# A change to a kernel

A Trainium2 kernel in Tile for eight cores. Each change is traced through the code before it is run; then its result is given, and at the end why.

## The inputs

From the reference program:

~~~python
kernel_name = 'mk_adj_resnorm_d2_adj_r2_614c04'
~~~

The reference program's inputs, by name, type and shape, before any split over the cores:

~~~text
x: bfloat16 [8, 1024, 128]
adj: bfloat16 [1024, 1024]
L0_gnn_Theta1: bfloat16 [640, 128]
L0_gnn_bias: bfloat16 [128]
L1_gnn_W: bfloat16 [128, 128]
L1_gnn_a_src: bfloat16 [128, 1]
L1_gnn_a_dst: bfloat16 [128, 1]
~~~

## The kernel

This version passes the check below.

~~~python
import concourse.bass as bass
import concourse.tile as tile
from concourse import mybir
from concourse.masks import make_identity
F32 = mybir.dt.float32
BF = mybir.dt.bfloat16
ALU = mybir.AluOpType
ACT = mybir.ActivationFunctionType
ENG = mybir.EngineType
P = 128
T = 8
N = 1024
PARTS = [(0, 3), (3, 6), (6, 8)]
ACT_S = [(5, 7), (1, 3, 5, 7), (1, 3, 5, 7)]
def input_shard_spec():
    return {"x": (("core_a", "core_b", "hbm"), None, None)}
def kernel(tc, ins, outs):
    nc = tc.nc
    x, adj = ins["x"], ins["adj"]
    theta, bias = ins["L0_gnn_Theta1"], ins["L0_gnn_bias"]
    W, a_src, a_dst = ins["L1_gnn_W"], ins["L1_gnn_a_src"], ins["L1_gnn_a_dst"]
    out = outs[0]
    mm = nc.tensor.matmul
    with (
        tc.tile_pool(name="c", bufs=1) as c,
        tc.tile_pool(name="w", bufs=3) as wk,
        tc.tile_pool(name="pt", bufs=2, space=bass.MemoryType.PSUM) as pt,
        tc.tile_pool(name="pm", bufs=5, space=bass.MemoryType.PSUM) as pm,
        tc.tile_pool(name="pd", bufs=1, space=bass.MemoryType.PSUM) as pd,
        tc.manual_schedule(engines={ENG.PE, ENG.DVE, ENG.Activation}),
    ):
        xn = c.tile([P, T, P], BF, name="xn")
        nc.sync.dma_start(out=xn[:], in_=x[0].rearrange("(p t) f -> p t f", t=T))
        th = c.tile([P, 5, P], BF, name="th")
        nc.sync.dma_start(out=th[:], in_=theta[:, :].rearrange("(k f) o -> f k o", f=P))
        A = [c.tile([P, N], BF, name=f"A{t}") for t in range(T)]
        adjv = adj[:, :].rearrange("(p t) w -> p t w", t=T)
        for t in range(T):
            nc.sync.dma_start(out=A[t][:], in_=adjv[:, t, :])
        Wt = c.tile([P, P], BF, name="Wt")
        nc.scalar.dma_start(out=Wt[:], in_=W[:, :])
        av = c.tile([P, 2], BF, name="av")
        nc.scalar.dma_start(out=av[:, 0:1], in_=a_src[:, :])
        nc.scalar.dma_start(out=av[:, 1:2], in_=a_dst[:, :])
        nc.scalar.preload_act_table_set("natural_log_exp_and_others")
        warm = c.tile([P, 512], BF, name="warm")
        nc.vector.memset(warm[:], 0.0)
        brow = c.tile([P, 4, P], BF, name="brow")
        nc.vector.memset(brow[:], 0.0)
        onr = c.tile([P, P], BF, name="onr")
        nc.vector.memset(onr[:], 0.0)
        nc.vector.memset(onr[0:1, :], 1.0)
        eps = c.tile([P, 1], F32, name="eps")
        nc.vector.memset(eps[:], 1e-5)
        ident = c.tile([P, P], BF, name="ident")
        make_identity(nc, ident[:])
        nid = c.tile([P, P], BF, name="nid")
        nc.gpsimd.tensor_scalar(nid[:], ident[:], -1.0, None, ALU.mult)
        cm = c.tile([P, P], BF, name="cm")
        nc.gpsimd.tensor_scalar(cm[:], ident[:], -1.0 / P, None, ALU.add)
        nc.gpsimd.dma_start(out=brow[0:1, :, :], in_=bias[:].unsqueeze(0).unsqueeze(0).to_broadcast([1, 4, P]))
        wps = pd.tile([P, 512], F32, name="wps", tag="d")
        def keep_warm(n):
            for _ in range(n):
                mm(wps[:], lhsT=warm[:, 0:P], rhs=warm[:], start=True, stop=True)
        keep_warm(5)
        t24 = c.tile([P, P], F32, name="t24")
        thA = c.tile([P, P], BF, name="thA")
        thB = c.tile([P, P], BF, name="thB")
        thC = c.tile([P, P], BF, name="thC")
        nc.gpsimd.tensor_add(thB[:], th[:, 1, :], th[:, 3, :])
        xT = c.tile([P, T, P], BF, name="xT")
        u = c.tile([P, T, P], BF, name="u")
        y = c.tile([P, T, P], BF, name="y")
        u_ps = [pt.tile([P, 4, P], F32, name=f"u_ps{h}", tag="t") for h in range(2)]
        mk = [c.tile([P, N], BF, name=f"mk{t}") for t in range(T)]
        mT = c.tile([P, T, T, P], BF, name="mT")
        def strided(tl, t):
            return tl[:].rearrange("p (q s) -> p q s", s=T)[:, :, t]
        def mask_tile(t):
            nc.vector.tensor_scalar(mk[t][:], A[t][:], 0.0, None, ALU.is_gt)
            nc.vector.tensor_tensor(strided(mk[t], t), strided(A[t], t), nid[:], ALU.is_gt)
        def mask_transpose(t):
            m_ps = pt.tile([P, T, P], BF, name="m_ps", tag="t")
            for s in range(T):
                nc.tensor.transpose(m_ps[:, s, :], strided(mk[t], s), ident[:])
            if t in (5, 7):
                nc.vector.tensor_copy(mT[:, :, t, :], m_ps[:])
            else:
                nc.scalar.copy(mT[:, :, t, :], m_ps[:])
        def strided_mm(h, s_, ps, rhs):
            for k in range(4):
                mm(ps[h][:, k, :], lhsT=strided(A[s_], h * 4 + k), rhs=rhs[:, s_, :], start=False, stop=(s_ == T - 1), skip_group_check=True)
        for h in range(2):
            hs = slice(h * 4, h * 4 + 4)
            xT_ps = pm.tile([P, 4, P], BF, name="xT_ps", tag="m")
            for k in range(4):
                nc.tensor.transpose(xT_ps[:, k, :], xn[:, h * 4 + k, :], ident[:])
            if h == 0:
                nc.scalar.copy(xT[:, hs, :], xT_ps[:])
            else:
                nc.vector.tensor_copy(xT[:, hs, :], xT_ps[:])
        nc.vector.tensor_add(t24[:], th[:, 2, :], th[:, 4, :])
        nc.vector.tensor_scalar(thC[:], t24[:], 2.0, None, ALU.mult)
        nc.gpsimd.tensor_sub(thA[:], th[:, 0, :], t24[:])
        y_ps = [pm.tile([P, 4, P], F32, name=f"y_ps{h}", tag="m") for h in range(2)]
        z_ps = [pm.tile([P, 4, P], F32, name=f"z_ps{h}", tag="m") for h in range(2)]
        Wx = c.tile([P, P], BF, name="Wx")
        wT = c.tile([P, P], BF, name="wT")
        wa = c.tile([P, 2], BF, name="wa")
        wp = pm.tile([P, 2, P], F32, name="wp", tag="m")
        keep_warm(1)
        mm(wp[:, 0, :], lhsT=cm[:], rhs=Wt[:], start=True, stop=True)
        mm(wp[:, 1, :], lhsT=Wt[:], rhs=cm[:], start=True, stop=True)
        keep_warm(1)
        for h in range(2):
            hs = slice(h * 4, h * 4 + 4)
            for k in range(4):
                mm(u_ps[h][:, k, :], lhsT=xT[:, h * 4 + k, :], rhs=thC[:], start=(k == 0), stop=True, skip_group_check=True)
            if h == 0:
                nc.scalar.copy(u[:, hs, :], u_ps[h][:])
            else:
                nc.vector.tensor_copy(u[:, hs, :], u_ps[h][:])
        for k in range(T):
            mm(y_ps[k // 4][:, k % 4, :], lhsT=xT[:, k, :], rhs=thB[:], start=(k % 4 == 0), stop=False, skip_group_check=True)
        nc.scalar.copy(wT[:], wp[:, 1, :])
        nc.scalar.copy(Wx[:], wp[:, 0, :])
        for h in range(2):
            mm(z_ps[h][:], lhsT=onr[:], rhs=brow[:], start=True, stop=False, skip_group_check=True)
        def hop1(s_):
            strided_mm(0, s_, y_ps, u)
            strided_mm(1, s_, y_ps, u)
        def zinit(h):
            for k in range(4):
                mm(z_ps[h][:, k, :], lhsT=xT[:, h * 4 + k, :], rhs=thA[:], start=False, stop=False, skip_group_check=True)
        for s in range(T):
            hop1(s)
            mask_tile(s)
            if s == 1:
                zinit(0)
                zinit(1)
            if s == 2:
                wa_ps = pt.tile([P, 2], F32, name="wa_ps", tag="t")
                mm(wa_ps[:], lhsT=wT[:], rhs=av[:], start=True, stop=True)
                nc.vector.tensor_copy(wa[:], wa_ps[:])
            if 3 <= s < 7:
                mask_transpose(s - 3)
        nc.scalar.copy(y[:, 0:4, :], y_ps[0][:])
        nc.vector.tensor_copy(y[:, 4:8, :], y_ps[1][:])
        mask_transpose(4)
        r = c.tile([P, T, P], BF, name="r")
        rT = c.tile([P, T, P], BF, name="rT")
        xp = c.tile([P, T, P], BF, name="xp")
        R = c.tile([P, T, P], BF, name="R")
        dR = c.tile([P, T, P], BF, name="dR")
        hv = c.tile([P, T, P + 1], BF, name="hv")
        chv = c.tile([P, T, P + 1], BF, name="chv")
        q = c.tile([P, T], F32, name="q")
        v = c.tile([P, T], F32, name="v")
        vr = c.tile([P, T], F32, name="vr")
        cq = c.tile([P, T], F32, name="cq")
        nb = c.tile([P, T], F32, name="nb")
        rs = c.tile([P, T], F32, name="rs")
        Rc = c.tile([P, T], BF, name="Rc")
        Rf = c.tile([P, T], F32, name="Rf")
        ee = c.tile([P, T, 2], F32, name="ee")
        def hop2(h, s0, s1):
            for s in range(s0, s1):
                for k in range(4):
                    mm(z_ps[h][:, k, :], lhsT=strided(A[s], h * 4 + k), rhs=y[:, s, :], start=False, stop=(s == T - 1), skip_group_check=True)
        def stats(src, nt, rs_ap):
            st = wk.tile([P, nt, 6], F32, name="st", tag="st")
            mv = wk.tile([P, nt, 2], F32, name="mv", tag="mv")
            for k in range(nt):
                nc.vector.bn_stats(st[:, k, :], src(k))
            for k in range(nt):
                nc.vector.bn_aggr(mv[:, k, :], st[:, k, :])
            nc.scalar.activation(rs_ap, mv[:, :, 1], ACT.Ln, bias=eps[:])
            nc.scalar.activation(rs_ap, rs_ap, ACT.Exp, scale=-0.5)
            return mv
        def ln1_r(h):
            hs = slice(h * 4, h * 4 + 4)
            nc.vector.scalar_tensor_tensor(r[:, hs, :], z_ps[h][:], 0.0, xn[:, hs, :], ALU.max, ALU.add)
        def ln1_a(h):
            hs = slice(h * 4, h * 4 + 4)
            tp = pt.tile([P, 4, P], BF, name="tp", tag="t")
            for k in range(4):
                nc.tensor.transpose(tp[:, k, :], r[:, h * 4 + k, :], ident[:])
            nc.scalar.copy(rT[:, hs, :], tp[:])
            stats(lambda k: r[:, h * 4 + k, :], 4, rs[:, hs])
        e_ps, h_ps = {}, {}
        def ln1_e(h):
            e_ps[h] = pt.tile([P, 4, 2], F32, name="e_ps", tag="t")
            for k in range(4):
                mm(e_ps[h][:, k, :], lhsT=rT[:, h * 4 + k, :], rhs=wa[:], start=True, stop=True)
            h_ps[h] = pm.tile([P, 4, P], F32, name="h_ps", tag="m")
            for k in range(4):
                mm(h_ps[h][:, k, :], lhsT=rT[:, h * 4 + k, :], rhs=Wx[:], start=True, stop=True)
        def ln1_ee(h):
            hs = slice(h * 4, h * 4 + 4)
            nc.vector.tensor_tensor(ee[:, hs, :], e_ps[h][:], rs[:, hs].unsqueeze(2).to_broadcast([P, 4, 2]), ALU.mult)
            nc.scalar.activation(Rc[:, hs], ee[:, hs, 0], ACT.Exp, scale=0.8)
            nc.scalar.activation(v[:, hs], ee[:, hs, 1], ACT.Exp)
            nc.scalar.activation(q[:, hs], ee[:, hs, 1], ACT.Exp, scale=-0.8)
        def ln1_R(h):
            hs = slice(h * 4, h * 4 + 4)
            R_ps = pm.tile([P, 4, P], F32, name="R_ps", tag="m")
            for k in range(4):
                mm(R_ps[:, k, :], lhsT=Rc[:, h * 4 + k:h * 4 + k + 1].to_broadcast([P, P]), rhs=ident[:], start=True, stop=True)
            nc.scalar.copy(R[:, hs, :], R_ps[:])
            nc.scalar.copy(hv[:, hs, 0:P], h_ps[h][:])
        def ln1_small(h):
            hs = slice(h * 4, h * 4 + 4)
            nc.vector.tensor_tensor(vr[:, hs], v[:, hs], rs[:, hs], ALU.mult)
            with nc.allow_low_precision(reason="bf16 matmul operand"):
                nc.vector.reciprocal(hv[:, hs, P:P + 1], rs[:, hs].unsqueeze(2))
            nc.vector.tensor_tensor(cq[:, hs], q[:, hs], vr[:, hs], ALU.mult)
            nc.vector.tensor_scalar(nb[:, hs], cq[:, hs], -1.0, None, ALU.mult)
            for k in (1, 3):
                t = h * 4 + k
                nc.gpsimd.tensor_scalar(chv[:, t, :], hv[:, t, :], cq[:, t:t + 1], None, ALU.mult)
        def ln1_d(h):
            hs = slice(h * 4, h * 4 + 4)
            nc.vector.tensor_copy(Rf[:, hs], Rc[:, hs])
            for k in range(4):
                t = h * 4 + k
                nc.vector.tensor_scalar(dR[:, t, :], ident[:], Rf[:, t:t + 1], None, ALU.mult)
        def ln1_x(h):
            for k in range(4):
                t = h * 4 + k
                nc.gpsimd.tensor_scalar(xp[:, t, :], r[:, t, :], rs[:, t:t + 1], None, ALU.mult)
        hop2(0, 0, 4)
        hop2(1, 0, 4)
        hop2(0, 4, 8)
        ln1_r(0)
        hop2(1, 4, 7)
        ln1_a(0)
        hop2(1, 7, 8)
        ln1_r(1)
        mask_transpose(5)
        keep_warm(1)
        ln1_e(0)
        ln1_ee(0)
        ln1_a(1)
        keep_warm(1)
        mask_transpose(6)
        ln1_R(0)
        ln1_small(0)
        keep_warm(1)
        ln1_e(1)
        mask_transpose(7)
        ln1_ee(1)
        keep_warm(2)
        ln1_d(0)
        ln1_R(1)
        ln1_small(1)
        ln1_x(0)
        ln1_d(1)
        ln1_x(1)
        ats = {}
        def attend(part, i0, i1, act):
            nt = i1 - i0
            at = pm.tile([P, 3, P + 1], F32, name="at_ps", tag="m")
            ats[part] = at
            dve = [s for s in range(T) if s not in act]
            cps, prs = {}, {}
            def cmm(s):
                cps[s] = pt.tile([P, nt, P], F32, name="cp", tag="t")
                for k in range(nt):
                    mm(cps[s][:, k, :], lhsT=strided(mk[i0 + k], s), rhs=dR[:, i0 + k, :], start=True, stop=True)
            def dmax(s):
                prs[s] = wk.tile([P, nt, P], BF, name="pr", tag="pr")
                nc.vector.tensor_scalar(prs[s][:], R[:, i0:i1, :], q[:, s:s + 1], vr[:, s:s + 1], ALU.max, ALU.mult)
            def attn(lt, rhs, first=False, last=False):
                for k in range(nt):
                    mm(at[:, k, :], lhsT=lt(k), rhs=rhs, start=(first and k == 0), stop=last, skip_group_check=True)
            order = []
            di, ai = list(dve), list(act)
            for j in range(T):
                if di and (len(ai) == 0 or len(di) >= len(ai)):
                    order.append(di.pop(0))
                else:
                    order.append(ai.pop(0))
            for s in act[:2]:
                cmm(s)
            for s in dve[:2]:
                dmax(s)
            nd = na = 2
            for j, s in enumerate(order):
                last = j == T - 1
                pp = wk.tile([P, nt, P], BF, name="pp", tag=("pa" if s in act else "pp"))
                if s in act:
                    nc.scalar.activation(pp[:], cps[s][:], ACT.Relu, scale=vr[:, s:s + 1], bias=nb[:, s:s + 1])
                    attn(lambda k: mT[:, s, i0 + k, :], chv[:, s, :], first=(j == 0))
                    attn(lambda k: pp[:, k, :], hv[:, s, :], last=last)
                    if na < len(act):
                        cmm(act[na])
                        na += 1
                else:
                    nc.vector.tensor_tensor(pp[:], prs[s][:], mT[:, s, i0:i1, :], ALU.mult)
                    if nd < len(dve):
                        dmax(dve[nd])
                        nd += 1
                    attn(lambda k: pp[:, k, :], hv[:, s, :], first=(j == 0), last=last)
        def epilogue(part, i0, i1):
            nt = i1 - i0
            at = ats[part]
            rd = wk.tile([P, nt], F32, name="rd", tag="rd")
            nc.vector.reciprocal(rd[:], at[:, 0:nt, P])
            g = wk.tile([P, nt, P], BF, name="g", tag="g")
            E = wk.tile([P, nt, P], BF, name="E", tag="E")
            G = wk.tile([P, nt, P], BF, name="G", tag="G")
            nc.vector.tensor_tensor(g[:], at[:, 0:nt, 0:P], rd[:].unsqueeze(2).to_broadcast([P, nt, P]), ALU.mult)
            nc.scalar.activation(E[:], g[:], ACT.Exp)
            nc.vector.tensor_scalar(G[:], g[:], 0.0, None, ALU.max)
            nc.vector.tensor_scalar(E[:], E[:], 1.0, None, ALU.min)
            na = (nt + 1) // 2
            r2 = [pm.tile([P, n, P], F32, name="r2", tag="m") for n in (na, nt - na)]
            for b, (k0, k1) in enumerate(((0, na), (na, nt))):
                mm(r2[b][:], lhsT=ident[:], rhs=xp[:, i0 + k0:i0 + k1, :], start=True, stop=False)
                mm(r2[b][:], lhsT=ident[:], rhs=G[:, k0:k1, :], start=False, stop=False)
            for b, (k0, k1) in enumerate(((0, na), (na, nt))):
                mm(r2[b][:], lhsT=ident[:], rhs=E[:, k0:k1, :], start=False, stop=True)
            src = lambda k: r2[0][:, k, :] if k < na else r2[1][:, k - na, :]
            rs2 = wk.tile([P, nt], F32, name="rs2", tag="rs2")
            nm2 = wk.tile([P, nt], F32, name="nm2", tag="nm2")
            mv = stats(src, nt, rs2[:])
            nc.vector.scalar_tensor_tensor(nm2[:], mv[:, :, 0], -1.0, rs2[:], ALU.mult, ALU.mult)
            ot = c.tile([P, nt, P], BF, name=f"ot{part}")
            for k in range(nt):
                if k < na:
                    nc.scalar.activation(ot[:, k, :], src(k), ACT.Identity, scale=rs2[:, k:k + 1], bias=nm2[:, k:k + 1])
                else:
                    nc.vector.tensor_scalar(ot[:, k, :], src(k), rs2[:, k:k + 1], nm2[:, k:k + 1], ALU.mult, ALU.add)
            every = c.tile([P, 8, nt, P], BF, name=f"every{part}")
            with tc.collective(replica_groups=[list(range(8))], shared_outs=[every[:]], sems=1) as cc:
                (recv,) = cc.sems
                inc = cc.remote_dma_broadcast_einops(every[:], ot[:], remote_sem=recv, repeat="R p t f -> S p R t f")
                cc.wait_inc(recv, inc, acquire=[every[:]])
            ov = out[:, :, :].rearrange("b (p t) f -> p b t f", t=T)
            for b in range(2):
                nc.sync.dma_start(out=ov[:, 4 * b:4 * b + 4, i0:i1, :], in_=every[:, 4 * b:4 * b + 4, :, :])
        for part, (i0, i1) in enumerate(PARTS):
            attend(part, i0, i1, ACT_S[part])
            if part > 0:
                epilogue(part - 1, *PARTS[part - 1])
        epilogue(len(PARTS) - 1, *PARTS[-1])
~~~

## The check

Each version is built for the chip and then run in the instruction-level simulator with its race detector on. The run must end, and the outputs must be finite and agree with the reference within bounds. A version can fail by a data race, a semaphore race, a deadlock, NaN or inf, wrong values, a read of memory that it has not written, or a refusal by the build. The simulator fills memory that was never written with NaN and refuses most reads of bytes that still belong to an earlier tile. Tile gives a tile its slot at its first write; tiles of one tag take their slots in the order in which the code first writes them, while other ready work may be reordered; a deadlock over slots is found when the kernel is built. The race detector takes semaphore waits and drains, with what follows from them, as order. Queue order serves between TensorE's matmuls and transposes, except in the row-tile case below; on another engine it does not order a compute instruction's write after an earlier compute instruction's read, whatever the distance. It also counts as data races, when nothing orders them, two engines on one PSUM bank and 32-partition quadrant, reads included; two matmuls from different row tiles of one tiling mode into one bank and quadrant; and two Pool instructions in which different Q7 cores both read or both write the same 16 partitions, the cores being counted from each operand's start partition. A wait on an engine's compute instruction covers its earlier compute instructions. Most reads of SBUF or PSUM bytes last written under another tensor's name are refused, padding included.

## Change 1, to the kernel above

~~~diff
--- before.py
+++ after.py
@@ -11,7 +11,8 @@
 T = 8
 N = 1024
 PARTS = [(0, 3), (3, 6), (6, 8)]
-ACT_S = [(5, 7), (1, 3, 5, 7), (1, 3, 5, 7)]
+ACT_S = [(3, 5, 7), (1, 3, 5, 6, 7), (1, 3, 5, 7)]
+CQ = (1, 3, 5, 6, 7)
 def input_shard_spec():
     return {"x": (("core_a", "core_b", "hbm"), None, None)}
 def kernel(tc, ins, outs):
@@ -77,15 +78,18 @@
         mT = c.tile([P, T, T, P], BF, name="mT")
         def strided(tl, t):
             return tl[:].rearrange("p (q s) -> p q s", s=T)[:, :, t]
-        def mask_tile(t):
+        def mask_gt(t):
             nc.vector.tensor_scalar(mk[t][:], A[t][:], 0.0, None, ALU.is_gt)
+        def mask_diag(t):
             nc.vector.tensor_tensor(strided(mk[t], t), strided(A[t], t), nid[:], ALU.is_gt)
-        def mask_transpose(t):
+        def mask_transpose(t, eng):
             m_ps = pt.tile([P, T, P], BF, name="m_ps", tag="t")
             for s in range(T):
                 nc.tensor.transpose(m_ps[:, s, :], strided(mk[t], s), ident[:])
-            if t in (5, 7):
+            if eng == "v":
                 nc.vector.tensor_copy(mT[:, :, t, :], m_ps[:])
+            elif eng == "p":
+                nc.gpsimd.tensor_copy(mT[:, :, t, :], m_ps[:])
             else:
                 nc.scalar.copy(mT[:, :, t, :], m_ps[:])
         def strided_mm(h, s_, ps, rhs):
@@ -135,19 +139,22 @@
                 mm(z_ps[h][:, k, :], lhsT=xT[:, h * 4 + k, :], rhs=thA[:], start=False, stop=False, skip_group_check=True)
         for s in range(T):
             hop1(s)
-            mask_tile(s)
-            if s == 1:
+            mask_gt(s)
+            if s:
+                mask_diag(s - 1)
+            if s == 0:
                 zinit(0)
+            if s == 2:
                 zinit(1)
-            if s == 2:
+            if s == 4:
                 wa_ps = pt.tile([P, 2], F32, name="wa_ps", tag="t")
                 mm(wa_ps[:], lhsT=wT[:], rhs=av[:], start=True, stop=True)
                 nc.vector.tensor_copy(wa[:], wa_ps[:])
-            if 3 <= s < 7:
-                mask_transpose(s - 3)
         nc.scalar.copy(y[:, 0:4, :], y_ps[0][:])
         nc.vector.tensor_copy(y[:, 4:8, :], y_ps[1][:])
-        mask_transpose(4)
+        mask_diag(T - 1)
+        mask_transpose(0, "s")
+        mask_transpose(1, "v")
         r = c.tile([P, T, P], BF, name="r")
         rT = c.tile([P, T, P], BF, name="rT")
         xp = c.tile([P, T, P], BF, name="xp")
@@ -181,13 +188,17 @@
         def ln1_r(h):
             hs = slice(h * 4, h * 4 + 4)
             nc.vector.scalar_tensor_tensor(r[:, hs, :], z_ps[h][:], 0.0, xn[:, hs, :], ALU.max, ALU.add)
-        def ln1_a(h):
+        def ln1_t(h):
             hs = slice(h * 4, h * 4 + 4)
             tp = pt.tile([P, 4, P], BF, name="tp", tag="t")
             for k in range(4):
                 nc.tensor.transpose(tp[:, k, :], r[:, h * 4 + k, :], ident[:])
             nc.scalar.copy(rT[:, hs, :], tp[:])
-            stats(lambda k: r[:, h * 4 + k, :], 4, rs[:, hs])
+        def ln1_s(h):
+            stats(lambda k: r[:, h * 4 + k, :], 4, rs[:, h * 4:h * 4 + 4])
+        def ln1_a(h):
+            ln1_t(h)
+            ln1_s(h)
         e_ps, h_ps = {}, {}
         def ln1_e(h):
             e_ps[h] = pt.tile([P, 4, 2], F32, name="e_ps", tag="t")
@@ -214,20 +225,16 @@
             nc.vector.tensor_tensor(vr[:, hs], v[:, hs], rs[:, hs], ALU.mult)
             with nc.allow_low_precision(reason="bf16 matmul operand"):
                 nc.vector.reciprocal(hv[:, hs, P:P + 1], rs[:, hs].unsqueeze(2))
+            nc.vector.tensor_copy(Rf[:, hs], Rc[:, hs])
             nc.vector.tensor_tensor(cq[:, hs], q[:, hs], vr[:, hs], ALU.mult)
-            nc.vector.tensor_scalar(nb[:, hs], cq[:, hs], -1.0, None, ALU.mult)
-            for k in (1, 3):
-                t = h * 4 + k
+            nc.gpsimd.tensor_scalar(nb[:, hs], cq[:, hs], -1.0, None, ALU.mult)
+        def ln1_c(ts):
+            for t in ts:
                 nc.gpsimd.tensor_scalar(chv[:, t, :], hv[:, t, :], cq[:, t:t + 1], None, ALU.mult)
-        def ln1_d(h):
-            hs = slice(h * 4, h * 4 + 4)
-            nc.vector.tensor_copy(Rf[:, hs], Rc[:, hs])
-            for k in range(4):
-                t = h * 4 + k
-                nc.vector.tensor_scalar(dR[:, t, :], ident[:], Rf[:, t:t + 1], None, ALU.mult)
-        def ln1_x(h):
-            for k in range(4):
-                t = h * 4 + k
+        def ln1_d(t):
+            nc.vector.tensor_scalar(dR[:, t, :], ident[:], Rf[:, t:t + 1], None, ALU.mult)
+        def ln1_x(ts):
+            for t in ts:
                 nc.gpsimd.tensor_scalar(xp[:, t, :], r[:, t, :], rs[:, t:t + 1], None, ALU.mult)
         hop2(0, 0, 4)
         hop2(1, 0, 4)
@@ -237,28 +244,17 @@
         ln1_a(0)
         hop2(1, 7, 8)
         ln1_r(1)
-        mask_transpose(5)
-        keep_warm(1)
         ln1_e(0)
+        ln1_t(1)
         ln1_ee(0)
-        ln1_a(1)
-        keep_warm(1)
-        mask_transpose(6)
+        ln1_s(1)
+        mask_transpose(2, "v")
         ln1_R(0)
         ln1_small(0)
-        keep_warm(1)
         ln1_e(1)
-        mask_transpose(7)
-        ln1_ee(1)
         keep_warm(2)
-        ln1_d(0)
-        ln1_R(1)
-        ln1_small(1)
-        ln1_x(0)
-        ln1_d(1)
-        ln1_x(1)
         ats = {}
-        def attend(part, i0, i1, act):
+        def attend(part, i0, i1, act, hooks):
             nt = i1 - i0
             at = pm.tile([P, 3, P + 1], F32, name="at_ps", tag="m")
             ats[part] = at
@@ -276,20 +272,30 @@
                     mm(at[:, k, :], lhsT=lt(k), rhs=rhs, start=(first and k == 0), stop=last, skip_group_check=True)
             order = []
             di, ai = list(dve), list(act)
-            for j in range(T):
-                if di and (len(ai) == 0 or len(di) >= len(ai)):
-                    order.append(di.pop(0))
-                else:
-                    order.append(ai.pop(0))
-            for s in act[:2]:
-                cmm(s)
+            if part == 0:
+                order = sorted(dve) + sorted(act)
+            else:
+                for j in range(T):
+                    if di and (len(ai) == 0 or len(di) >= len(ai)):
+                        order.append(di.pop(0))
+                    else:
+                        order.append(ai.pop(0))
+            nd = na = 0
+            if part > 0:
+                for s in act[:2]:
+                    cmm(s)
+                na = 2
             for s in dve[:2]:
                 dmax(s)
-            nd = na = 2
+            nd = 2
             for j, s in enumerate(order):
                 last = j == T - 1
                 pp = wk.tile([P, nt, P], BF, name="pp", tag=("pa" if s in act else "pp"))
                 if s in act:
+                    if na == 0:
+                        for s_ in act[:2]:
+                            cmm(s_)
+                        na = 2
                     nc.scalar.activation(pp[:], cps[s][:], ACT.Relu, scale=vr[:, s:s + 1], bias=nb[:, s:s + 1])
                     attn(lambda k: mT[:, s, i0 + k, :], chv[:, s, :], first=(j == 0))
                     attn(lambda k: pp[:, k, :], hv[:, s, :], last=last)
@@ -302,46 +308,70 @@
                         dmax(dve[nd])
                         nd += 1
                     attn(lambda k: pp[:, k, :], hv[:, s, :], first=(j == 0), last=last)
+                for f in hooks.get(j, ()):
+                    f()
         def epilogue(part, i0, i1):
             nt = i1 - i0
-            at = ats[part]
-            rd = wk.tile([P, nt], F32, name="rd", tag="rd")
-            nc.vector.reciprocal(rd[:], at[:, 0:nt, P])
-            g = wk.tile([P, nt, P], BF, name="g", tag="g")
-            E = wk.tile([P, nt, P], BF, name="E", tag="E")
-            G = wk.tile([P, nt, P], BF, name="G", tag="G")
-            nc.vector.tensor_tensor(g[:], at[:, 0:nt, 0:P], rd[:].unsqueeze(2).to_broadcast([P, nt, P]), ALU.mult)
-            nc.scalar.activation(E[:], g[:], ACT.Exp)
-            nc.vector.tensor_scalar(G[:], g[:], 0.0, None, ALU.max)
-            nc.vector.tensor_scalar(E[:], E[:], 1.0, None, ALU.min)
             na = (nt + 1) // 2
-            r2 = [pm.tile([P, n, P], F32, name="r2", tag="m") for n in (na, nt - na)]
-            for b, (k0, k1) in enumerate(((0, na), (na, nt))):
-                mm(r2[b][:], lhsT=ident[:], rhs=xp[:, i0 + k0:i0 + k1, :], start=True, stop=False)
-                mm(r2[b][:], lhsT=ident[:], rhs=G[:, k0:k1, :], start=False, stop=False)
-            for b, (k0, k1) in enumerate(((0, na), (na, nt))):
-                mm(r2[b][:], lhsT=ident[:], rhs=E[:, k0:k1, :], start=False, stop=True)
-            src = lambda k: r2[0][:, k, :] if k < na else r2[1][:, k - na, :]
-            rs2 = wk.tile([P, nt], F32, name="rs2", tag="rs2")
-            nm2 = wk.tile([P, nt], F32, name="nm2", tag="nm2")
-            mv = stats(src, nt, rs2[:])
-            nc.vector.scalar_tensor_tensor(nm2[:], mv[:, :, 0], -1.0, rs2[:], ALU.mult, ALU.mult)
-            ot = c.tile([P, nt, P], BF, name=f"ot{part}")
-            for k in range(nt):
-                if k < na:
-                    nc.scalar.activation(ot[:, k, :], src(k), ACT.Identity, scale=rs2[:, k:k + 1], bias=nm2[:, k:k + 1])
-                else:
-                    nc.vector.tensor_scalar(ot[:, k, :], src(k), rs2[:, k:k + 1], nm2[:, k:k + 1], ALU.mult, ALU.add)
-            every = c.tile([P, 8, nt, P], BF, name=f"every{part}")
-            with tc.collective(replica_groups=[list(range(8))], shared_outs=[every[:]], sems=1) as cc:
-                (recv,) = cc.sems
-                inc = cc.remote_dma_broadcast_einops(every[:], ot[:], remote_sem=recv, repeat="R p t f -> S p R t f")
-                cc.wait_inc(recv, inc, acquire=[every[:]])
-            ov = out[:, :, :].rearrange("b (p t) f -> p b t f", t=T)
-            for b in range(2):
-                nc.sync.dma_start(out=ov[:, 4 * b:4 * b + 4, i0:i1, :], in_=every[:, 4 * b:4 * b + 4, :, :])
-        for part, (i0, i1) in enumerate(PARTS):
-            attend(part, i0, i1, ACT_S[part])
-            if part > 0:
-                epilogue(part - 1, *PARTS[part - 1])
-        epilogue(len(PARTS) - 1, *PARTS[-1])
+            d = {}
+            def s0():
+                at = ats[part]
+                rd = wk.tile([P, nt], F32, name="rd", tag="rd")
+                nc.vector.reciprocal(rd[:], at[:, 0:nt, P])
+                g = wk.tile([P, nt, P], BF, name="g", tag="g")
+                nc.vector.tensor_tensor(g[:], at[:, 0:nt, 0:P], rd[:].unsqueeze(2).to_broadcast([P, nt, P]), ALU.mult)
+                E = wk.tile([P, nt, P], BF, name="E", tag="E")
+                nc.scalar.activation(E[:], g[:], ACT.Exp)
+                G = wk.tile([P, nt, P], BF, name="G", tag="G")
+                nc.vector.tensor_scalar(G[:], g[:], 0.0, None, ALU.max)
+                d.update(E=E, G=G)
+            def s1():
+                E, G = d["E"], d["G"]
+                nc.vector.tensor_scalar(E[:], E[:], 1.0, None, ALU.min)
+                r2 = [pm.tile([P, n, P], F32, name="r2", tag="m") for n in (na, nt - na)]
+                for b, (k0, k1) in enumerate(((0, na), (na, nt))):
+                    mm(r2[b][:], lhsT=ident[:], rhs=xp[:, i0 + k0:i0 + k1, :], start=True, stop=False)
+                    mm(r2[b][:], lhsT=ident[:], rhs=G[:, k0:k1, :], start=False, stop=False)
+                for b, (k0, k1) in enumerate(((0, na), (na, nt))):
+                    mm(r2[b][:], lhsT=ident[:], rhs=E[:, k0:k1, :], start=False, stop=True)
+                d["src"] = lambda k: r2[0][:, k, :] if k < na else r2[1][:, k - na, :]
+            def s2():
+                d["rs2"] = wk.tile([P, nt], F32, name="rs2", tag="rs2")
+                d["mv"] = stats(d["src"], nt, d["rs2"][:])
+            def s3():
+                rs2, src = d["rs2"], d["src"]
+                nm2 = wk.tile([P, nt], F32, name="nm2", tag="nm2")
+                nc.vector.scalar_tensor_tensor(nm2[:], d["mv"][:, :, 0], -1.0, rs2[:], ALU.mult, ALU.mult)
+                ot = c.tile([P, nt, P], BF, name=f"ot{part}")
+                for k in range(nt):
+                    if k < na:
+                        nc.scalar.activation(ot[:, k, :], src(k), ACT.Identity, scale=rs2[:, k:k + 1], bias=nm2[:, k:k + 1])
+                    else:
+                        nc.vector.tensor_scalar(ot[:, k, :], src(k), rs2[:, k:k + 1], nm2[:, k:k + 1], ALU.mult, ALU.add)
+                every = c.tile([P, 8, nt, P], BF, name=f"every{part}")
+                with tc.collective(replica_groups=[list(range(8))], shared_outs=[every[:]], sems=1) as cc:
+                    (recv,) = cc.sems
+                    inc = cc.remote_dma_broadcast_einops(every[:], ot[:], remote_sem=recv, repeat="R p t f -> S p R t f")
+                    cc.wait_inc(recv, inc, acquire=[every[:]])
+                ov = out[:, :, :].rearrange("b (p t) f -> p b t f", t=T)
+                for b in range(2):
+                    nc.sync.dma_start(out=ov[:, 4 * b:4 * b + 4, i0:i1, :], in_=every[:, 4 * b:4 * b + 4, :, :])
+            return s0, s1, s2, s3
+        hooks0 = {
+            0: [lambda: ln1_ee(1)],
+            1: [lambda: ln1_small(1), lambda: ln1_R(1), lambda: ln1_c((1, 3)), lambda: ln1_c((5, 6, 7)), lambda: mask_transpose(4, "s"), lambda: [ln1_d(t) for t in (0, 1, 2)]],
+            2: [lambda: ln1_x((0, 1, 2)), lambda: mask_transpose(3, "s")],
+            3: [lambda: [ln1_d(t) for t in (3, 4, 5)]],
+            5: [lambda: mask_transpose(5, "v")],
+            7: [lambda: ln1_x((3, 4, 5)), lambda: ln1_x((6, 7))],
+        }
+        attend(0, *PARTS[0], ACT_S[0], hooks0)
+        e0 = epilogue(0, *PARTS[0])
+        e0[0]()
+        hooks1 = {1: [e0[1]], 2: [lambda: mask_transpose(6, "s")], 3: [e0[2]], 4: [lambda: [ln1_d(t) for t in (6, 7)], lambda: mask_transpose(7, "s")], 5: [e0[3]]}
+        attend(1, *PARTS[1], ACT_S[1], hooks1)
+        e1 = epilogue(1, *PARTS[1])
+        e1[0]()
+        attend(2, *PARTS[2], ACT_S[2], {1: [e1[1]], 3: [e1[2]], 5: [e1[3]]})
+        for f in epilogue(2, *PARTS[2]):
+            f()
~~~

### Trace

1. The diff, hunk by hunk.
 - `ACT_S` becomes `(3,5,7)`, `(1,3,5,6,7)`, `(1,3,5,7)`; `CQ` is new and never read.
 - `mask_tile` splits into `mask_gt`/`mask_diag`, touching `mk`. `mask_transpose(t, eng)` picks DVE, Pool or ACT for the copy out of `m_ps` (pool `pt`, tag "t", 2 slots).
 - The hop1 loop moves `zinit`, `wa_ps` and the masks. Only mask transposes 0 and 1 stay before hop2.
 - `ln1_a` splits into `ln1_t`/`ln1_s`.
 - `ln1_small` takes over `Rf`, moves `nb` to Pool and drops the `chv` writes, which go to `ln1_c`. `ln1_d` and `ln1_x` now take tile indices.
 - The prologue drops `ln1_ee(1)`, `ln1_small(1)`, `ln1_R(1)` and most mask transposes; these become hooks.
 - `attend` gains hooks, a sorted order for part 0 and a late `cmm` for part 0.
 - `epilogue` becomes four stages `s0`..`s3`; tags "m", "g", "E", "G", "st", "mv", "rs2", "nm2" remain.

2. Masks. Is a diagonal written before its use? `mask_gt(s)` runs for s=0..7, `mask_diag(s-1)` for s=1..7, and `mask_diag(T - 1)` follows the loop. All eight precede `mask_transpose(0, "s")`, so the transposes see complete tiles. Deferring a diagonal changes no value, since `mask_gt` of another t writes another `mk`.

3. `zinit(0)` now comes at s=0 and `zinit(1)` at s=2. Both z banks were started by `mm(z_ps[h][:], lhsT=onr[:], rhs=brow[:], start=True...)` before the loop, and zinit uses `start=False`. The skill's PSUM page says such a matmul adds where the bit is set; the whole bank was written, so it adds. `wa_ps` at s=4 reads `wT`, copied before the loop. Closed.

4. New engine operands. The Pool `nb` reads and writes SBUF only. The "p" copy out of `m_ps` would put Pool on PSUM, but the calls pass only "s" and "v", so that branch emits nothing.

5. Tag "m", 5 slots, in first-write order: xT0, xT1, wp, y0, y1, z0, z1, h0, R0, h1, at0, R1. When at0 is written, h1 is live, while h0 and R0 have been read by `ln1_R(0)` and z0, z1 by `ln1_r`. R1 at hook 1 makes three live at most (at0, h1, R1). In part 1: at1 and two r2 tiles; in part 2: at2 and two r2 tiles. Five slots suffice.

6. Tag "t" in the prologue: u0, u1, wa, m0, m1, tp0, e0, tp1, m2, e1. At `tp1`, e0 is live and is read later by `ln1_ee(0)`, while tp0 was read by the rT copy. At m2, e0 and tp1 both have earlier readers. At e1, m2 has its DVE copy earlier. In part 0, hook 0 reads e1 before m4 and m3 are made in hooks 1 and 2. All fit two slots.

7. Part 0, `act=(3,5,7)`, `dve=[0,1,2,4,6]`, order `[0,1,2,4,6,3,5,7]`. Before the loop: dmax(0), dmax(1), `nd=2`. Trip j=0: dmax(2), nd=3, then hook 0 `ln1_ee(1)`, writing q and v columns 4..7. Trip j=1: `dmax(dve[3])`, that is dmax(4), reads `q[:, 4:5]` and `vr[:, 4:5]`. Who wrote vr column 4? Only `ln1_small(1)`: `nc.vector.tensor_tensor(vr[:, hs], v[:, hs], rs[:, hs], ALU.mult)`. That sits in hook 1, and `for f in hooks.get(j, ())` runs after the body of j=1. Nothing writes vr columns 4..7 earlier. dmax(4) therefore reads never-written bytes, on DVE ahead of the write. This is a certain fault if the kernel reaches the simulator.

8. Part 0 at j=5 makes cps3 and cps5, then cps7 after the activation of s=3. Hook 5 makes m5, with cps5 and cps7 live. m5 needs cps5's slot, freed by the ACT activation at j=6. m5's copy is on DVE ("v"), so ACT can go from s=3 to s=5 without it; PE waits on ACT, and ACT waits on an earlier `cmm(5)`. No cycle here.

9. Part 1, `act=(1,3,5,6,7)`, `dve=[0,2,4]`. The order rule with `len(di) >= len(ai)`: 3 against 5 gives 1; 3 against 4 gives 3; 3 against 3 gives 0; 2 against 3 gives 5; 2 against 2 gives 2; 1 against 2 gives 6; 1 against 1 gives 4; then 7. Order `[1,3,0,5,2,6,4,7]`.
 - Before the loop: cmm(1), cmm(3) fill both slots.
 - j=0: activation s=1 frees one; cmm(5) takes it; na=3.
 - j=1: activation s=3 frees one; cmm(6) takes it; na=4. Hook 1 touches only "m".
 - j=2, s=0: DVE path, no "t" tile. Hook 2: `mask_transpose(6, "s")`.

10. Can m6 get a slot at hook 2? The two slots hold cps5 and cps6. Their readers are the activations at j=3 and j=5. m6's first write, a PE transpose, must wait for the activation of s=5 on ACT. But m6's copy is `nc.scalar.copy(mT[:, :, t, :], m_ps[:])`, written on ACT at hook 2, before the j=3 activation. The kernel has `tc.manual_schedule(engines={ENG.PE, ENG.DVE, ENG.Activation})`, which on its face keeps the written order on ACT. ACT's copy waits for PE's transposes; these wait for cps5's slot; that waits for the activation behind the copy. This is a cycle. PE cannot escape by order either: cps5 and cps6 are first written before m6.

11. Does the second such hook repeat it? After j=3, cmm(7) is made, so at hook 4 cps6 and cps7 are live. `mask_transpose(7, "s")` needs cps6's slot, read by ACT at j=5, behind its copy. The same shape appears again.

12. The remaining places. mT rows 3, 4, 5 come in part 0's hooks, and 6, 7 in part 1's, before their readers. `dR` 3..5 and 6..7 precede their parts. `xp` 0..2 is written in hook 2, before e0. `chv` for 1,3,5,6,7 follows `ln1_R(1)` and `ln1_small(1)`. These close.

13. Weighing. Two faults stand: the slot cycle of step 10 and the early vr read of step 7. The cycle is met first, because slots are given at build time, before any simulated read. It rests on ACT keeping written order, which the `manual_schedule` line states. Were ACT free to reorder, the never-written vr column would still fail. The forecast is a deadlock found by the build.

Verdict before the run: it deadlocks (chance of passing: 3 in 100).

### Result

The version deadlocked.

~~~text
concourse.bass_interp.DeadlockException: Deadlock detected!
Tile m_ps_707 (needed by I-708, InstMatmult from kernel.py::88) is waiting for a slot of tag 't' of pool 'pt' (bufs=2); all of that tag's slots are held by cp_675, cp_687.
If the tiles on a line above must be live at the same time, raise bufs= for their tag or give some of them another tag.
Core 0, ins I-709, InstMatmult from kernel.py::88 deadlocked waiting for instruction I-708, InstMatmult from kernel.py::88 to start in instruction I-709
Core 0, ins I-710, InstMatmult from kernel.py::88 deadlocked waiting for instruction I-708, InstMatmult from kernel.py::88 to start in instruction I-710
~~~

## Trying a fix

Step 10 found it: m_ps_707 is m6 of part 1's hook 2, its holders cp_675 and cp_687 are cps5 and cps6, and I-708 is its first transpose. Step 11's m7 repeats it; step 7's early vr read is separate. All three are mended.

~~~diff
--- before.py
+++ after.py
@@ -359,6 +359,6 @@
             return s0, s1, s2, s3
         hooks0 = {
-            0: [lambda: ln1_ee(1)],
-            1: [lambda: ln1_small(1), lambda: ln1_R(1), lambda: ln1_c((1, 3)), lambda: ln1_c((5, 6, 7)), lambda: mask_transpose(4, "s"), lambda: [ln1_d(t) for t in (0, 1, 2)]],
+            0: [lambda: ln1_ee(1), lambda: ln1_small(1)],
+            1: [lambda: ln1_R(1), lambda: ln1_c((1, 3)), lambda: ln1_c((5, 6, 7)), lambda: mask_transpose(4, "s"), lambda: [ln1_d(t) for t in (0, 1, 2)]],
             2: [lambda: ln1_x((0, 1, 2)), lambda: mask_transpose(3, "s")],
             3: [lambda: [ln1_d(t) for t in (3, 4, 5)]],
@@ -369,5 +369,5 @@
         e0 = epilogue(0, *PARTS[0])
         e0[0]()
-        hooks1 = {1: [e0[1]], 2: [lambda: mask_transpose(6, "s")], 3: [e0[2]], 4: [lambda: [ln1_d(t) for t in (6, 7)], lambda: mask_transpose(7, "s")], 5: [e0[3]]}
+        hooks1 = {1: [e0[1]], 3: [e0[2]], 4: [lambda: [ln1_d(t) for t in (6, 7)]], 5: [e0[3], lambda: mask_transpose(6, "s")], 6: [lambda: mask_transpose(7, "s")]}
         attend(1, *PARTS[1], ACT_S[1], hooks1)
         e1 = epilogue(1, *PARTS[1])
~~~

At hook 5 the activation of s=6 has freed a slot and only cps7 is live, so m6 fits; its ACT copy frees the slot for m7 at hook 6. Both precede part 2, the first reader of rows 6 and 7. ln1_small(1) in hook 0 needs only rs and the results of ln1_ee(1), and now precedes dmax(4). Tag "m" is unchanged. The remaining risk is a further fault in the parts that the build had not reached. Chance of passing: 87 in 100.

The patched version passed the check.

The pass shows that no slot cycle remains and that the simulated run stays in bounds; the patched version was not run on a chip. The patch cures the cycle. It gives up hooks 2 and 4 for mask transposes 6 and 7, which now come at hooks 5 and 6. Copying both on DVE at their old hooks is another place to mend, untried. No run tested the `ln1_small(1)` move alone, so its need rests on the code.

## Why change 1 failed

The deciding rule joins the two slots of tag "t" (message) with the written order on ACT (code): a copy must not wait for a slot that a later instruction of its own engine frees. Before the change every mask transpose stood ahead of `attend`, so none met a live `cp` tile, and `ln1_small(1)` stood ahead of every `dmax`.

On a chip. The build stops while the instructions are being ordered, so no program exists and nothing reaches a chip.

On a chip. The build stops while the instructions are being ordered, so no program exists and nothing reaches a chip.

The trace in hindsight. The forecast was right. Steps 9 and 10 decided it and hold. Step 10 took from the `manual_schedule` line that ACT keeps its written order; the deadlock supports this. Step 8's finding that tile 5's hook makes no cycle agrees with the message, which points to part 1, and with the patched version, which keeps that hook and passes.

Step 7's second fault is real in the code, but no run showed it: the build stopped first, and the patched version already has `ln1_small(1)` in hook 0, ahead of `dmax(4)`. Step 11's second cycle was not reached either.

To carry over. When work is moved into hooks inside a loop that prefetches tiles of the same tag, count the live slots at each hook and check whether the new tile's reader sits, on an engine kept in written order, ahead of the instruction that frees a slot.
